# A change to a kernel

A Trainium2 kernel in raw Bass. Each change is traced through the code before it is run; then its result is given, and at the end why.

## The kernel

This version passes the check below. Parts that the changes do not touch are left out, as marked.

~~~python
from contextlib import ExitStack
import numpy as np
import concourse.bass as bass
from concourse import mybir
P = 128
F32 = mybir.dt.float32
F32R = mybir.dt.float32r
BF16 = mybir.dt.bfloat16
I32 = mybir.dt.int32
U32 = mybir.dt.uint32
ALU = mybir.AluOpType
ACT = mybir.ActivationFunctionType
AX = mybir.AxisListType
T, D = 2048, 256
KD = D // P
# ... lines 16 to 18 left out
PAD = 4
EPS = 1e-5
HA, HV, TAPS = 6, 64, 4
# ... lines 22 to 25 left out
HB, HD = 16, 16
# ... lines 27 to 30 left out
STK = 3 * HD
# ... lines 32 to 34 left out
def now(it, k=1, n=1):
    return (it + 1) * n + k
def before(it, k=1, n=1):
    return it * n + k
def build(nc, t, out):
    ctx = ExitStack()
    with ctx:
        def sb(name, shape, dt=F32):
            return ctx.enter_context(nc.sbuf_tensor(name, shape, dt))
        def sem(name):
            return ctx.enter_context(nc.semaphore(name))
# ... lines 46 to 50 left out
        xTh = sb("xTh", [P, KD, PAD + T], F32R)
        xTl = sb("xTl", [P, KD, PAD + T], F32R)
        xTf = sb("xTf", [P, KD, 2, CH])
        xn = sb("xn", [P, T // P, XW])
        stats = sb("stats", [P, TPC, 6])
# ... lines 56 to 58 left out
        minus_half = sb("minus_half", [P, 32])
        ident = sb("ident_sb", [P, P])
# ... lines 61 to 65 left out
        def xcols(it, t0=0, n=TPC):
# ... lines 67 to 111 left out
        def tail_pe(pe, tl, it):
            pe.wait_ge(tl.xn_ready, now(it + tl.turn0, TPC, TPC))
            for k in range(KD):
                for i in range(TPC):
                    last = pe.transpose(psY[:, k, i * P:(i + 1) * P], xn[:, it * TPC + i, k * P:(k + 1) * P], ident[:])
            last.then_inc(tl.xT_ready, 1)
        def tail_act(act, tl, it):
            act.wait_ge(tl.xT_ready, now(it + tl.turn0))
            act.activation(xTh[:, :, bass.ds(it * CH + tl.base, CH)], psY[:], ACT.Copy).then_inc(tl.xh_ready, 1)
        def tail_rows_act(act, tl, it):
            act.wait_ge(tl.xT_ready, now(it + tl.turn0))
            act.activation(xTf[:, :, it % 2], psY[:], ACT.Copy).then_inc(tl.xh_ready, 1)
# ... lines 124 to 126 left out
        recurrence(nc, t, x, xn, xTh, xTl, xTf, yT, psY, bank, t0, tl, credit, tail_stats_dve, tail_xn_dve, tail_split_dve,
                   tail_pool, tail_pe, tail_act, tail_rows_act, early_sem, ident, minus_half, m, consts_in, x_chunk)
        nc.clear_and_free_semaphores(early_sems)
        nc.all_engine_barrier()
        ffn_sems = {}
        stored = sem("stored")
        common = (x, xn, xTh, xTl, xTf, stats, meanvar, vareps, rstd, minus_half, bank, sem)
# ... lines 134 to 140 stand in the diff
    return [p // 32 if u == 0 else 4 + (p % 64) // 32 for p in range(P)]
def recurrence(nc, t, x, xn, xTh, xTl, xTf, yT, psY, bank, t0, tl, credit, tail_stats_dve, tail_xn_dve, tail_split_dve,
               tail_pool, tail_pe, tail_act, tail_rows_act, osem, ident, minus_half, m, consts_in, x_chunk):
    ctx = ExitStack()
    with ctx:
        def sb(name, shape, dt=F32):
            return ctx.enter_context(nc.sbuf_tensor(name, shape, dt))
        sem = osem
# ... lines 149 to 246 left out
        with nc.Block() as block:
            @block.sync
            def _(sp):
                def rows(c):
                    tiles = slice(c * TPC, (c + 1) * TPC)
# ... lines 252 to 271 left out
            def _(pe):
# ... lines 273 to 275 left out
                def angles(it, u):
# ... lines 277 to 279 left out
                    for j in range(TAPS):
                        for k in range(KD):
                            cols = bass.ds(it * CH + PAD - TAPS + 1 + j, CH)
                            for wt, xx in ((wfh, xTh), (wfl, xTh), (wfh, xTl)):
                                last = pe.matmul(psV[:, u], wt[:, k, j, u * P:(u + 1) * P], xx[:, k, cols],
# ... lines 285 to 288 left out
                def project(it, dst, wh, wl, c0, c1):
                    n = 0
                    for k in range(KD):
                        cols = bass.ds(it * CH + PAD, CH)
                        for wt, xx in ((wh, xTh), (wl, xTh), (wh, xTl)):
                            last = pe.matmul(dst, wt[:, k, c0:c1], xx[:, k, cols],
# ... lines 295 to 310 left out
                def betas(it):
                    pe.wait_ge(sgl_ready, now(it))
                    for u in range(UNITS):
                        pe.matmul(psB[:, u], sel[:, 2 + u], sgh[:], start=True, stop=False)
                        last = pe.matmul(psB[:, u], sel[:, 2 + u], sgl[:], start=False, stop=True)
                    last.then_inc(beta_ready, 1)
                def alphas(it):
                    pe.wait_ge(o2_ready, before(it, NOUT, NOUT))
                    for u in range(UNITS):
                        pe.matmul(psF[:, u], sel[:, u], sgh[:], start=True, stop=False)
                        last = pe.matmul(psF[:, u], sel[:, u], sgl[:], start=False, stop=True)
                    last.then_inc(alpha_ready, 1)
                def squares(it):
                    if it == 0:
                        pe.wait_ge(gate_in, 16 * len(gate_loads))
                    for g in range(GT):
                        pe.wait_ge(sq_ready, now(it, g + 1, GT))
                        for i in range(TPC):
                            last = pe.matmul(psB[:, 0, i * HA:(i + 1) * HA], sq[:, g, i * P:(i + 1) * P],
# ... lines 330 to 332 left out
                def rms_spread(it, u):
                    pe.wait_ge(rms_ready, now(it, u + 1, NRMS))
                    heads = (4, 5, 4, 5) if u else (0, 1, 2, 3)
                    for i in range(TPC):
                        for j, h in enumerate(heads):
                            last = pe.matmul(psF[32 * j:32 * (j + 1), u, i * P:(i + 1) * P],
# ... lines 339 to 744 left out
        def sb(name, shape, dt=F32):
            return octx.enter_context(nc.sbuf_tensor("f_" + name, shape, dt))
# ... lines 747 to 760 left out
        self.both = sb("both", [P, NE, TPC], BF16)
# ... lines 762 to 767 left out
        self.half = sb("half", [P, 1])
# ... lines 769 to 779 left out
        self.back = nc.dram_tensor("back", (2 * 2 * T, D), F32, kind="Internal").ap()
# ... lines 781 to 804 left out
        rows = self.gu[:].rearrange("p k c -> p (k c)")[:, 0:n * 4 * D]
# ... lines 806 to 823 left out
XW = 272
FILLS = 8
NGRP = T // P // TPC
PART = (17, 22)
NG = sum(PART)
YB = 4
# ... lines 830 to 838 left out
    earlier = ORDER[:ORDER.index((kind, i))]
# ... lines 840 to 846 left out
def tile_no(turn, j):
    return turn * NG + j
def uses(n, i, ring):
    return (n - 1 - i) // ring + 1 if n > i else 0
# ... lines 851 to 857 left out
        mm = pe.matmul(dst[:, 0:NE], xT[:, k, b // TPC % 2, b % TPC * P:(b % TPC + 1) * P], m.r_raw[:, k], start=k == 0, stop=k == KD - 1)
# ... lines 859 to 878 left out
        mm = pe.matmul(dst[:, NE * TPC:COUNTS], m.ones[:], m.both[:, :, i], start=i == 0, stop=i == TPC - 1, skip_group_check=True)
# ... lines 880 to 885 left out
        self.dve, self.m, self.turn, self.g, self.n = dve, m, turn, g, 0
# ... lines 887 to 949 left out
class Table:
    def __init__(self, dve, m, turn, part):
        self.dve, self.m, self.turn, self.part, self.n = dve, m, turn, part, 0
# ... lines 953 to 956 left out
    def tiles(self):
        dve, m = self.dve, self.m
        half = P / 2 - 0.5
        self.step(dve.tensor_tensor(m.cnt[:], m.next[:], m.first_row[:], ALU.subtract))
        self.step(dve.tensor_scalar(m.tiles_e[:], m.cnt[:], half if self.part else -half, 1.0 / P, ALU.add, ALU.mult))
        self.step(dve.tensor_scalar(m.tiles_e[:], m.tiles_e[:], MAGIC, -MAGIC, ALU.add, ALU.add))
        if self.part:
            self.step(dve.tensor_copy(m.next[:], m.first_row[:]))
            self.step(dve.tensor_tensor(m.tiles_e[:], m.tiles_e[:], m.done[:], ALU.subtract))
            self.step(dve.tensor_tensor(m.weight[:, 0:NE - 1], m.done[:, 0:NE - 1], m.done[:, 1:NE], ALU.subtract))
            self.step(dve.tensor_copy(m.weight[:, NE - 1:NE], m.done[:, NE - 1:NE]))
            self.step(dve.tensor_tensor(m.weight[:], m.weight[:], m.tiles_e[:], ALU.add))
# ... lines 969 to 977 left out
    def rows(self):
# ... lines 979 to 1007 left out
def experts(nc, m, x, xn, xTh, xTl, xTf, stats, meanvar, vareps, rstd, minus_half, bank, osem, sems, ident, last, lead=None,
            out=None, stored=None):
    G, G0 = NG, PART[0]
# ... lines 1011 to 1014 left out
    turn = int(last)
    g3 = NGRP - 1
    ctx = ExitStack()
    def sem(name):
        if name not in sems:
            sems[name] = osem("f_" + name)
        return sems[name]
    with ctx:
        def sb(name, shape, dt=F32):
            return ctx.enter_context(nc.sbuf_tensor(f"f{turn + 1}_{name}", shape, dt))
# ... lines 1025 to 1033 left out
        back = sb("back", [P, NGRP, 2, TPC, D]) if last else None
# ... lines 1035 to 1040 left out
        dn_done, y_done = sem("dn"), sem("y")
        aimed = sem("aimed")
        y_out = [sem(f"y_out{i}") for i in range(YB)]
        back_in = [[sem(f"back_in{g}{e}") for e in range(2)] for g in range(NGRP)]
        mix_done, x_new = sem("mix"), sem("x_new")
        def tiles(j):
            return tile_no(turn, j)
# ... lines 1048 to 1050 left out
        with nc.Block() as block:
            @block.sync
            def _(sp):
# ... lines 1054 to 1066 left out
                def bring(g):
                    if g == 0:
                        for r in range(YB):
                            sp.wait_ge(y_out[r], 16 * uses(tile_no(turn, G), r, YB))
                    for e in range(2):
                        r0 = (2 * turn + e) * T + g * TPC * P
                        sp.dma_start(back[:, g, e], m.back[r0:r0 + TPC * P].rearrange("(b p) d -> p b d", p=P))\
                          .then_inc(back_in[g][e], 16)
                for s in range(-3, STEPS):
                    if 0 <= s + 3 < G:
# ... lines 1077 to 1082 stand in the diff
                    for g in range(NGRP):
                        sp.wait_ge(mix_done, g + 1)
# ... lines 1085 to 1088 left out
            def _(pool):
                def send_back(j):
                    g = tiles(j)
                    pool.wait_ge(y_done, g + 1)
                    pool.wait_ge(aimed, 3 * (g + 1))
                    pool.indirect_dma_start(m.back, bass.IndirectOffsetOnAxis(target[:, g % AR:g % AR + 1], 0),
                                            yout[:, g % YB], None, bounds_check=2 * 2 * T - 1, oob_is_err=False).then_inc(y_out[g % YB], 16)
                for j in range(G):
                    send_back(j)
                    if 0 <= j - SEND_AT < len(SENDS):
                        pool_scatter(pool, m, xn, turn, g3, *SENDS[j - SEND_AT])
                    if not last and j >= LEAD_FROM and j % 2 == 0 and (j - LEAD_FROM) // 2 < lead["pads"]:
                        lead["pad"](pool, (j - LEAD_FROM) // 2)
                def first_rows(g):
                    pool.wait_ge(back_in[g][0], 16)
                    pool.tensor_tensor(xgrp(g), xgrp(g), back[:, g, 0].rearrange("p b d -> p (b d)"), ALU.add).then_inc(x_new, 1)
                if last:
# ... lines 1106 to 1112 stand in the diff
                    g = tiles(j)
                    pe.wait_ge(x_in[g % XB], 16 * (g // XB + 1))
                    pe.wait_ge(xt_done, g)
                    for k in range(KD):
                        mm = pe.transpose(psX[:, k * P:(k + 1) * P], xin[:, g % XB, k * P:(k + 1) * P], ident[:])
                    mm.then_inc(tx_done, 1)
                offset = {}
                def gate_up(j):
                    g = tiles(j)
# ... lines 1122 to 1141 left out
                def down(j):
# ... lines 1143 to 1147 left out
                    if g >= 2:
                        pe.wait_ge(y_done, g - 1)
# ... lines 1150 to 1155 left out
                for s in range(STEPS):
                    if s < G:
# ... lines 1158 to 1160 left out
                    if 0 <= s - 1 < G:
                        hid_transposed(s - 1)
                    if s + 1 < G:
# ... lines 1164 to 1169 stand in the diff
                    g = tiles(j)
                    act.wait_ge(tx_done, g + 1)
                    if g >= 2:
                        act.wait_ge(gu_done, g - 1)
                    act.activation(xt[:, g % 2], psX[:, 0:D], ACT.Copy).then_inc(xt_done, 1)
                def silu(j):
                    g = tiles(j)
# ... lines 1177 to 1180 left out
                def y_copy(j):
# ... lines 1182 to 1184 left out
                    if g >= YB:
                        act.wait_ge(y_out[g % YB], 16 * (g // YB))
                    act.activation(yout[:, g % YB], psY[:, g % 2, 0:D], ACT.Copy, scale=share[:, g % AR:g % AR + 1])\
                       .then_inc(y_done, 1)
                x_out(0)
                for s in range(STEPS):
                    if s < G:
                        silu(s)
                    if s + 1 < G:
                        x_out(s + 1)
                    if 0 <= s - 2 < G:
# ... lines 1196 to 1201 stand in the diff
                    g, r = tiles(j), tiles(j) % AR
                    row = xin[:, g % XB]
# ... lines 1204 to 1206 left out
                    if g >= AR:
                        dve.wait_ge(y_done, g - AR + 1)
                        dve.wait_ge(y_out[g % YB], 16 * (g // YB - 1))
# ... lines 1210 to 1212 left out
                    dve.scalar_tensor_tensor(share[:, r:r + 1], second[:, r:r + 1], row[:, X_TANH:X_TANH + 1],
                                             row[:, X_SHARE:X_SHARE + 1], ALU.mult, ALU.add).then_inc(aimed, 1)
                    dve.scalar_tensor_tensor(target[:, r:r + 1], second[:, r:r + 1], float(T),
                                             row[:, X_TOKEN:X_TOKEN + 1], ALU.mult, ALU.add).then_inc(aimed, 1)
                def hidden(j):
# ... lines 1218 to 1221 left out
                    dve.tensor_tensor(hid[:, g % 2], act_g[:, g % 2], psG[:, g % 2, FH:2 * FH], ALU.mult).then_inc(hid_done, 1)
# ... lines 1223 to 1236 left out
                for s in range(STEPS):
# ... lines 1238 to 1246 left out
                    if s == RANKS_AT + 1:
                        group.difference()
                        group.payload(xn)
                    if s == RANKS_AT + 4:
                        table.tiles()
                    if s == RANKS_AT + 5:
# ... lines 1253 to 1258 stand in the diff
def host_inputs(a):
    ev = np.arange(HV // 2) * 2
# ... lines 1261 to 1305 left out
def attention(nc, t, routing, x, xn, xTh, xTl, xTf, stats, meanvar, vareps, rstd, minus_half, bank, sem, ident):
    NB = T // P
    NHC = NB // 2
    RING = 6
# ... lines 1310 to 1317 left out
    if True:
        def sb(name, shape, dt=F32):
            return ctx.enter_context(nc.sbuf_tensor("b_" + name, shape, dt))
# ... lines 1321 to 1333 left out
        QS = sb("QS", [P, SLOTS, RING * P], F32R)
        KS = sb("KS", [P, SLOTS, RING * P], F32R)
# ... lines 1336 to 1386 left out
        def ring(n):
            return slice((n % RING) * P, (n % RING + 1) * P)
        def ring2(hc):
# ... lines 1390 to 1396 stand in the diff
        psU = [psY, psX]
        u_in = [[sem(f"u_in{r}{e}") for e in range(2)] for r in range(BR)]
        u_zero, u_first, u_mixed = sem("u_zero"), sem("u_first"), sem("u_mixed")
# ... lines 1400 to 1405 stand in the diff
        PROJ = {}
        for hc in range(1, NHC):
            PROJ[2 * hc - 2, 0] = ("lat", hc)
# ... lines 1409 to 1424 left out
        def stack_q(sp, hc):
            sp.wait_ge(ql_done, hc + 1)
            if hc < RING // 2:
                sp.wait_ge(q_pads, 2 * (hc + 1))
            if hc >= 3:
# ... lines 1430 to 1436 stand in the diff
            sp.wait_ge(kl_done, hc + 1)
            if hc < RING // 2:
                sp.wait_ge(k_pads, 2 * (hc + 1))
            if hc >= 3:
# ... lines 1441 to 1447 stand in the diff
            n = 0
            for k in range(KD):
                for w, xx in ((wh, xTh), (wl, xTh), (wh, xTl)):
# ... lines 1451 to 1456 left out
        def project_task(pe, what, hc):
            dst = landing(what, hc)
            if what == "lat":
                pe.wait_ge(u_xl, hc + 1)
# ... lines 1461 to 1509 left out
        def first_queries(pe, g):
            pe.wait_ge(wl_done, 2)
            mm = project(pe, landing("q", 0)[:, g * 2 * P:(g + 1) * 2 * P], "bq", g * P, (g + 1) * P, 0)
            if g == KD - 1:
                mm.then_inc(q_ready, 1)
        def high_task(act, what, hc):
            if what == "lat":
                act.wait_ge(lat_ready, hc + 1)
                if hc > 0:
                    act.wait_ge(v_ready, hc)
                act.activation(lath[:], psJ[0:LAT, 0:2 * P], ACT.Copy).then_inc(lath_done, 1)
            elif what == "q":
                act.wait_ge(q_ready, hc + 1)
                if hc > 0:
                    act.wait_ge(q_in[(hc - 1) % 2], halves(hc - 1))
                act.activation(qh[:].rearrange("p k c -> p (k c)"), landing(what, hc), ACT.Copy).then_inc(qh_done, 1)
            elif what == "k":
                act.wait_ge(k_ready, hc + 1)
                if hc > 0:
                    act.wait_ge(k_in[(hc - 1) % 2], halves(hc - 1))
                act.activation(kh[:].rearrange("p k c -> p (k c)"), psJ, ACT.Copy).then_inc(kh_done, 1)
            else:
                act.wait_ge(v_ready, hc + 1)
                if hc == 0:
                    act.wait_ge(v_ones, 1)
                if hc >= 3:
                    act.wait_ge(pv_done, quad(2 * hc - 4, NQUAD))
                r = 2 * hc % RING
                act.activation(V[:, r:r + 2, :, 0:HD],
                               landing(what, hc).rearrange("p (j h d) -> p j h d", j=2, d=HD), ACT.Copy).then_inc(v_done, 1)
        def low_task(dve, what, hc):
            if what == "lat":
                dve.wait_ge(lath_done, hc + 1)
                dve.tensor_tensor(latl[:], psJ[0:LAT, 0:2 * P], lath[:].bitcast(F32), ALU.subtract).then_inc(latl_done, 1)
            elif what == "q":
                dve.wait_ge(qh_done, hc + 1)
                dve.tensor_tensor(ql[:].rearrange("p k c -> p (k c)"), landing(what, hc),
                                  qh[:].rearrange("p k c -> p (k c)").bitcast(F32), ALU.subtract).then_inc(ql_done, 1)
            elif what == "k":
                dve.wait_ge(kh_done, hc + 1)
                dve.tensor_tensor(kl[:].rearrange("p k c -> p (k c)"), psJ,
                                  kh[:].rearrange("p k c -> p (k c)").bitcast(F32), ALU.subtract).then_inc(kl_done, 1)
        def load_weights(sp):
# ... lines 1553 to 1564 left out
        pads = [(QS, 0.0, q_pads), (KS, 1.0, k_pads)]
        pads = [(dst, r, hc, value, signal) for hc in range(RING // 2) for dst, value, signal in pads for r in (32, 96)]
        def pad(pool, i):
            dst, r, hc, value, signal = pads[i]
            pool.memset(dst[r:r + 32, :, ring2(hc)].bitcast(F32), value).then_inc(signal, 1)
        def padded(pool):
            for _, signal in ((QS, q_pads), (KS, k_pads)):
                pool.wait_ge(signal, 2 * (RING // 2))
        def weights_high(act):
            for i, n in enumerate(shapes):
                act.wait_ge(w_in[n], 16)
                act.activation(wh[n][:], raw[n], ACT.Copy).then_inc(wh_done, 1)
        def weights_low(dve):
            for i, n in enumerate(shapes):
                dve.wait_ge(wh_done, i + 1)
                dve.tensor_tensor(wl[n][:], raw[n], wh[n][:].bitcast(F32), ALU.subtract).then_inc(wl_done, 1)
            dve.wait_ge(wl_done, 5)
        def masks(dve):
            dve.memset(V[:], 1.0).then_inc(v_ones, 1)
            dve.memset(KP[:].bitcast(F32), 0.0).then_inc(kp_zero, 1)
            dve.memset(KPT[:].bitcast(F32), 0.0).then_inc(kp_zero, 1)
            dve.memset(VP[:], 0.0).then_inc(vp_zero, 1)
            dve.wait_ge(mask_in, 32)
# ... lines 1588 to 1595 stand in the diff
        prob = sb("prob", [P, 2, 2, 2 * 2 * P])
        pp = sb("pp", [P, 2 * P])
# ... lines 1598 to 1611 stand in the diff
                def max_rows(n):
                    sp.wait_ge(nmt_done, n + 1)
                    for half in range(2):
# ... lines 1615 to 1637 stand in the diff
                        max_rows(n - 1)
                    hc = n // 2 + 1
                    if hc < NHC and n % 2 == 0:
                        stack_q(sp, hc)
                        stack_k(sp, hc)
                    if n == NB - 1:
                        sp.wait_ge(v_done, NHC)
                        for hc in (NHC - 2, NHC - 1):
                            sp.wait_ge(q_in[hc % 2], halves(hc))
                            sp.wait_ge(k_in[hc % 2], halves(hc))
                        m.load_down(sp)
# ... lines 1649 to 1671 stand in the diff
                    r = 64 * half
                    pool.tensor_copy(KP[r:r + STK, :, half * PERSIST:(half + 1) * PERSIST],
                                     KS[r:r + STK, :, 0:PERSIST]).then_inc(kp_done, 1)
                    for i in range(NQUAD):
                        c = (2 * i + half) * PERSIST
                        pool.tensor_copy(KPT[r:r + STK + 1].rearrange("p (g i) c -> p g i c", g=2)[:, :, i, c:c + PERSIST],
                                         KS[r:r + STK + 1].rearrange("p (g i) c -> p g i c", g=2)[:, :, i, 0:PERSIST])\
                            .then_inc(kp_done, 1)
                pool.wait_ge(kp_done, 2 * (NQUAD + 1))
                def rstd_of(b):
                    pool.wait_ge(mv_done, b + 1)
                    pool.tensor_scalar(vareps[:, 0:1], meanvar[:, 0, 1:2], EPS, None, ALU.add).then_inc(ve_done, 1)
                    pool.wait_ge(ve_done, b + 1)
                    pool.wait_ge(xn_done, b)
                    pool.tensor_tensor(rstd[:, 0:1], vareps[:, 0:1], minus_half[:, 0:1], ALU.pow).then_inc(rstd_done, 1)
# ... lines 1687 to 1694 left out
                for n in range(PERIODS):
                    b = n - LEAD
                    for u in range(NSTEP):
                        if 0 <= b < NB and u >= 1:
                            keep(b, u - 1)
                        if (n, u) in SEND:
                            pool_scatter(pool, m, xn, 1, *SEND[n, u])
# ... lines 1702 to 1710 stand in the diff
                    if u == 0:
                        if n % 2 == 0:
# ... lines 1713 to 1729 left out
                    for i in range(2):
                        for half in range(2):
                            rows = slice(64 * half, 64 * half + STK)
# ... lines 1733 to 1756 left out
                def transposed(b, u):
# ... lines 1758 to 1765 left out
                    for i in range(2):
                        for w in range(2):
                            if b == 0 and w == 0:
                                continue
                            for half in range(2):
                                rows = slice(64 * half, 64 * half + 64)
# ... lines 1772 to 1850 left out
                def tail_transposed(b):
# ... lines 1852 to 1855 left out
                    if hc < NHC:
# ... lines 1857 to 1861 left out
                    if 0 <= b - 1 < ROUTED_BLOCKS - 1:
                        pe_block_logits(pe, m, xTf, b - 1, psJ[:, 2 * P:3 * P])
# ... lines 1864 to 1885 stand in the diff
                    for u in range(NSTEP):
# ... lines 1887 to 1911 left out
                            values(b, u - 2)
# ... lines 1913 to 1919 stand in the diff
                            pe.wait_ge(xh_done, ROUTED_BLOCKS)
                            pe.wait_ge(nmt_done, min(n, NB))
                            pe_block_logits(pe, m, xTf, ROUTED_BLOCKS - 1, psJ[:, 2 * P:3 * P])
                        if (n, u) in RANKS:
                            if n // 2 + 1 < NHC:
# ... lines 1925 to 1928 left out
            def _(act):
# ... lines 1930 to 1940 left out
                def expo_persist(b):
                    act.wait_ge(tp_ready, b)
                    act.wait_ge(vp_done, b)
                    act.activation(pp[:], psT[:, 0, 0:2 * P], ACT.Exp, scale=SCALE).then_inc(ep_done, 1)
                def values_out(b):
# ... lines 1946 to 1948 left out
                    act.activation(OT[:], psO, ACT.Copy).then_inc(ot_done, 1)
                def max_out(n):
# ... lines 1951 to 1953 left out
                    act.activation(nmT[:, n % 2], psJ[0:HB, 0:P], ACT.Copy).then_inc(nmt_done, 1)
                def out_high(b):
# ... lines 1956 to 1958 left out
                    act.activation(oTh[:].rearrange("p k c -> p (k c)"), psY[:, 0:D], ACT.Copy).then_inc(oh_done, 1)
                def tail_high(b):
                    act.wait_ge(xT_ready, b + 1)
                    if 0 <= b - 1 < ROUTED_BLOCKS - 1:
# ... lines 1963 to 1988 stand in the diff
                    for u in range(NSTEP):
# ... lines 1990 to 1995 left out
                            values_out(b - 1)
# ... lines 1997 to 2008 stand in the diff
                            out_high(n - 3)
# ... lines 2010 to 2013 left out
                        if (n, u) in RATIOS:
                            act_tanh(act, m, xn, 1, RATIOS[n, u])
            @block.vector
            def _(dve):
# ... lines 2018 to 2041 left out
                def normalize(b):
# ... lines 2043 to 2045 left out
                    dve.reciprocal(rinv[:], o_heads[:, :, HD]).then_inc(ri_done, 1)
                    dve.wait_ge(ri_done, b + 1)
                    dve.tensor_tensor(on[:].rearrange("p (h d) -> p h d", d=HD), o_heads[:, :, 0:HD],
                                      rinv[:].unsqueeze(2).broadcast_to([P, HB, HD]), ALU.mult).then_inc(on_done, 1)
                def out_low(b):
                    dve.wait_ge(oh_done, b + 1)
                    dve.tensor_tensor(oTl[:].rearrange("p k c -> p (k c)"), psY[:, 0:D],
                                      oTh[:].rearrange("p k c -> p (k c)").bitcast(F32), ALU.subtract).then_inc(ol_done, 1)
                def add_and_stats(b):
                    dve.wait_ge(y_ready, b + 1)
                    dve.tensor_tensor(xblk(b), psY[:, D:2 * D], xblk(b), ALU.add).then_inc(x_new, 1)
                    dve.wait_ge(x_new, b + 1)
                    dve.bn_stats(stats[:, 0, :], xblk(b)).then_inc(st_done, 1)
# ... lines 2059 to 2061 left out
                    dve.bn_aggr(meanvar[:, 0, :], stats[:, 0, :]).then_inc(mv_done, 1)
                def tail_norm(b):
                    dve.wait_ge(rstd_done, b + 1)
                    if b > 0:
# ... lines 2066 to 2111 stand in the diff
                    b = n - LEAD
                    for u in range(NSTEP):
# ... lines 2114 to 2130 left out
                        if u == 3 and (n, 2) in PROJ:
                            low_task(dve, *PROJ[n, 2])
                        if u == 4:
                            if 0 <= n - 3 < NB:
                                out_low(n - 3)
# ... lines 2136 to 2146 stand in the diff
                            group.compare()
                        if (n, u) in CHOOSE:
# ... lines 2149 to 2152 left out
                        if (n, u) in WEIGH:
                            group.difference()
                            group.payload(xn)
# ... lines 2156 to 2183 left out
~~~

## The check

Each version is built for the chip and then run in the instruction-level simulator with its race detector on. The run must end, and the outputs must be finite and agree with the reference within bounds. A version can fail by a data race, a semaphore race, a deadlock, NaN or inf, wrong values, a read of memory that it has not written, or a refusal by the build. The simulator fills memory that was never written with NaN and refuses most reads of bytes that still belong to an earlier tile. The race detector takes semaphore waits and drains, with what follows from them, as order. Queue order serves between TensorE's matmuls and transposes, except in the row-tile case below; on another engine it does not order a compute instruction's write after an earlier compute instruction's read, whatever the distance. It also counts as data races, when nothing orders them, two engines on one PSUM bank and 32-partition quadrant, reads included; two matmuls from different row tiles of one tiling mode into one bank and quadrant; and two Pool instructions in which different Q7 cores both read or both write the same 16 partitions, the cores being counted from each operand's start partition. A wait on an engine's compute instruction covers its earlier compute instructions. Most reads of SBUF or PSUM bytes last written under another tensor's name are refused, padding included.

## Change 1, to the kernel above

~~~diff
--- before.py
+++ after.py
@@ -134,7 +134,7 @@
         m.down.close()
         lead, periods = attention(nc, t, m, *common, ident)
         experts(nc, m, *common, ffn_sems, ident, last=False, lead=lead)
-        periods(ffn_sems)
+        periods()
         experts(nc, m, *common, ffn_sems, ident, last=True, out=out, stored=stored)
         m.down.close()
 def heads_of_tile(u):
@@ -1077,6 +1077,10 @@
                         load(s + 3)
                     if s == LEAD_FROM and not last:
                         lead["load_weights"](sp)
+                if not last:
+                    for r in range(YB):
+                        sp.wait_ge(y_out[r], 16 * uses(tile_no(turn, G), r, YB))
+                    lead["sp"](sp)
                 if last:
                     for g in range(NGRP):
                         bring(g)
@@ -1106,7 +1110,7 @@
                     for g in range(NGRP):
                         first_rows(g)
                 else:
-                    lead["padded"](pool)
+                    lead["pool"](pool)
             @block.tensor
             def _(pe):
                 def x_transposed(j):
@@ -1164,6 +1168,9 @@
                         x_transposed(s + 1)
                     if 0 <= s - 2 < G:
                         down(s - 2)
+                if not last:
+                    pe.wait_ge(y_done, tiles(G))
+                    lead["pe"](pe)
             @block.scalar
             def _(act):
                 def x_out(j):
@@ -1196,6 +1203,8 @@
                         y_copy(s - 2)
                     if s == RANKS_AT + 2:
                         act_tanh(act, m, xn, turn, g3)
+                if not last:
+                    lead["act"](act)
             @block.vector
             def _(dve):
                 def aim(j):
@@ -1253,6 +1262,8 @@
                         table.experts()
                     if s == RANKS_AT + 6:
                         table.rows()
+                if not last:
+                    lead["dve"](dve)
                 if last:
                     for g in range(NGRP):
                         second_rows(g)
@@ -1390,7 +1401,7 @@
             return slice((2 * hc % RING) * P, (2 * hc % RING + 2) * P)
         def xblk(b):
             return x[:, b * D:(b + 1) * D]
-        BR = 4
+        BR = 5
         FIRST_PAIRS = 3
         PAIRS = {(0, 1): 3, (0, 3): 4, (1, 0): 5, (1, 3): 6, (2, 0): 7}
         back = routing.gu_as_pairs(BR)
@@ -1400,6 +1411,9 @@
         u_st, u_mean, u_neg, u_ve = sem("u_st"), sem("u_mean"), sem("u_neg"), sem("u_ve")
         u_rs, u_off = sem("u_rs"), sem("u_off")
         u_xn, u_xT, u_xh, u_xl = sem("u_xn"), sem("u_xT"), sem("u_xh"), sem("u_xl")
+        u_pooled = sem("u_pooled")
+        u_mv, u_var = sb("u_mv", [P, 2, 2, 2]), sb("u_var", [P, 2])
+        u_rstd, u_shift = sb("u_rstd", [P, 2, 2]), sb("u_shift", [P, 2, 2])
         NSTEP = NQUAD + 1
         PERIODS = NB + 4
         QUAD_AT = {0: 0, 1: 1, 3: 2, 4: 3}
@@ -1430,7 +1444,7 @@
                 sp.wait_ge(t_ready, quad(2 * hc - 5, NQUAD))
             for half in range(2):
                 for blk, src in enumerate((qh, ql, qh)):
-                    rows = slice(64 * half + HD * blk, 64 * half + HD * blk + HD)
+                    rows = slice(64 * half + blk, 64 * half + STK, 3)
                     sp.dma_start(QS[rows, :, ring2(hc)].bitcast(F32),
                                  src[64 * half:64 * half + 64].bitcast(F32)).then_inc(q_in[hc % 2], 16)
         def stack_k(sp, hc):
@@ -1441,7 +1455,7 @@
                 sp.wait_ge(t_ready, quad(2 * hc - 4, NQUAD))
             for half in range(2):
                 for blk, src in enumerate((kh, kh, kl)):
-                    rows = slice(64 * half + HD * blk, 64 * half + HD * blk + HD)
+                    rows = slice(64 * half + blk, 64 * half + STK, 3)
                     sp.dma_start(KS[rows, :, ring2(hc)].bitcast(F32),
                                  src[64 * half:64 * half + 64].bitcast(F32)).then_inc(k_in[hc % 2], 16)
         def project(pe, dst, name, c0, c1, hc):
@@ -1588,8 +1602,135 @@
             dve.tensor_copy(maskT[:], maskf).then_inc(masks_done, 1)
             dve.tensor_copy(eye[:], ident[:]).then_inc(masks_done, 1)
             dve.tensor_copy(eye8[:], ident[:, 0:PERSIST].unsqueeze(1).broadcast_to([P, HB // 2, PERSIST])).then_inc(masks_done, 1)
-        lead = dict(load_weights=load_weights, pad=pad, pads=len(pads), padded=padded)
-    def periods(ffn_sems):
+        def xpair(p):
+            return x[:, 2 * p * D:(2 * p + 2) * D]
+        def pair_cols(p):
+            return slice(2 * p * P, (2 * p + 2) * P)
+        def pair_turned(p):
+            return psU[p % 2].rearrange("p (k c) -> p k c", k=KD)
+        def pair_back(p, e):
+            return back[:, p % BR, e].rearrange("p b d -> p (b d)")
+        def bring(sp, p):
+            if p >= BR:
+                sp.wait_ge(u_mixed, p - BR + 1)
+            for e in range(2):
+                r0 = e * T + 2 * p * P
+                sp.dma_start(back[:, p % BR, e], m.back[r0:r0 + 2 * P].rearrange("(b p) d -> p b d", p=P))\
+                  .then_inc(u_in[p % BR][e], 16)
+        def pair_first(pool, p):
+            pool.wait_ge(u_in[p % BR][0], 16 * (p // BR + 1))
+            pool.tensor_tensor(xpair(p), xpair(p), pair_back(p, 0), ALU.add).then_inc(u_first, 1)
+        def pair_second(pool, p):
+            pool.wait_ge(u_first, p)
+            pool.wait_ge(u_in[p % BR][1], 16 * (p // BR + 1))
+            pool.tensor_tensor(xpair(p), xpair(p), pair_back(p, 1), ALU.add).then_inc(u_pooled, 1)
+        def pair_deviation(pool, p):
+            pool.wait_ge(u_mean, 2 * (p + 1))
+            pool.tensor_scalar(u_var[:], u_mv[:, p % 2, :, 1], EPS, None, ALU.add).then_inc(u_ve, 1)
+            pool.wait_ge(u_ve, p + 1)
+            if p >= 2:
+                pool.wait_ge(u_xn, 2 * (p - 1))
+            pool.tensor_tensor(u_rstd[:, p % 2], u_var[:], minus_half[:, 0:2], ALU.pow).then_inc(u_rs, 1)
+            pool.wait_ge(u_rs, p + 1)
+            pool.wait_ge(u_neg, p + 1)
+            pool.tensor_tensor(u_shift[:, p % 2], u_rstd[:, p % 2], u_mv[:, p % 2, :, 0], ALU.mult).then_inc(u_off, 1)
+        def pair_transposed(pe, p):
+            if p >= 2:
+                pe.wait_ge(u_xl, p - 1)
+            for i in range(2):
+                pe.wait_ge(u_xn, 2 * p + i + 1)
+                for k in range(KD):
+                    mm = pe.transpose(pair_turned(p)[:, k, i * P:(i + 1) * P], xn[:, 2 * p + i, k * P:(k + 1) * P], ident[:])
+            mm.then_inc(u_xT, 1)
+        def pair_norm(act, p):
+            act.wait_ge(u_off, p + 1)
+            for i in range(2):
+                act.activation(xn[:, 2 * p + i, 0:D], xblk(2 * p + i), ACT.Identity, bias=u_shift[:, p % 2, i:i + 1],
+                               scale=u_rstd[:, p % 2, i:i + 1]).then_inc(u_xn, 1)
+        def pair_high(act, p):
+            act.wait_ge(u_xT, p + 1)
+            act.activation(xTh[:, :, pair_cols(p)], pair_turned(p), ACT.Copy).then_inc(u_xh, 1)
+        def mixed(dve, p):
+            if p == 0:
+                dve.wait_ge(u_in[0][0], 16)
+                dve.tensor_tensor(xpair(0), xpair(0), pair_back(0, 0), ALU.add).then_inc(u_zero, 1)
+                dve.wait_ge(u_zero, 1)
+            else:
+                dve.wait_ge(u_first, p)
+            dve.wait_ge(u_in[p % BR][1], 16 * (p // BR + 1))
+            dve.tensor_tensor(xpair(p), xpair(p), pair_back(p, 1), ALU.add).then_inc(u_mixed, 1)
+        def pair_stats(dve, p):
+            if p <= FIRST_PAIRS:
+                dve.wait_ge(u_mixed, p + 1)
+            else:
+                dve.wait_ge(u_pooled, p - FIRST_PAIRS)
+            for i in range(2):
+                dve.bn_stats(stats[:, 2 * (p % 2) + i, :], xblk(2 * p + i)).then_inc(u_st, 1)
+            dve.wait_ge(u_st, 2 * (p + 1))
+            if p >= 2:
+                dve.wait_ge(u_off, p - 1)
+            for i in range(2):
+                dve.bn_aggr(u_mv[:, p % 2, i, :], stats[:, 2 * (p % 2) + i, :]).then_inc(u_mean, 1)
+            dve.wait_ge(u_mean, 2 * (p + 1))
+            dve.tensor_scalar(u_mv[:, p % 2, :, 0], u_mv[:, p % 2, :, 0], -1.0, None, ALU.mult).then_inc(u_neg, 1)
+        def pair_low(dve, p):
+            dve.wait_ge(u_xh, p + 1)
+            dve.tensor_tensor(xTl[:, :, pair_cols(p)], pair_turned(p), xTh[:, :, pair_cols(p)].bitcast(F32),
+                              ALU.subtract).then_inc(u_xl, 1)
+        def lead_sp(sp):
+            for p in range(NHC):
+                bring(sp, p)
+            stack_k(sp, 0)
+        def lead_pool(pool):
+            for p in range(1, FIRST_PAIRS + 1):
+                pair_first(pool, p)
+                pair_deviation(pool, p - 1)
+            pair_first(pool, FIRST_PAIRS + 1)
+            pair_second(pool, FIRST_PAIRS + 1)
+            pair_deviation(pool, FIRST_PAIRS)
+            padded(pool)
+        def lead_pe(pe):
+            pair_transposed(pe, 0)
+            project_task(pe, "lat", 0)
+            first_queries(pe, 0)
+            project_task(pe, "k", 0)
+            first_queries(pe, 1)
+            pair_transposed(pe, 1)
+            project_task(pe, "v", 0)
+            pair_transposed(pe, 2)
+        def lead_act(act):
+            weights_high(act)
+            pair_norm(act, 0)
+            pair_high(act, 0)
+            pair_norm(act, 1)
+            high_task(act, "lat", 0)
+            high_task(act, "k", 0)
+            high_task(act, "q", 0)
+            pair_high(act, 1)
+            stack_q(act, 0)
+            pair_norm(act, 2)
+            high_task(act, "v", 0)
+            pair_high(act, 2)
+            pair_norm(act, 3)
+        def lead_dve(dve):
+            weights_low(dve)
+            masks(dve)
+            mixed(dve, 0)
+            pair_stats(dve, 0)
+            mixed(dve, 1)
+            pair_stats(dve, 1)
+            mixed(dve, 2)
+            pair_low(dve, 0)
+            mixed(dve, 3)
+            low_task(dve, "lat", 0)
+            pair_stats(dve, 2)
+            low_task(dve, "k", 0)
+            low_task(dve, "q", 0)
+            pair_low(dve, 1)
+            pair_stats(dve, 3)
+            pair_low(dve, 2)
+        lead = dict(load_weights=load_weights, pad=pad, pads=len(pads), sp=lead_sp, pool=lead_pool, pe=lead_pe, act=lead_act, dve=lead_dve)
+    def periods():
         early.close()
         routing.open_down(nc, 1)
         OT = sb("OT", [P, NQUAD * P])
@@ -1598,14 +1739,6 @@
         rinv = sb("rinv", [P, HB])
         on = sb("on", [P, D])
         oTh, oTl = sb("oTh", [P, KD, P], F32R), sb("oTl", [P, KD, P], F32R)
-        u_mv, u_var = sb("u_mv", [P, 2, 2, 2]), sb("u_var", [P, 2])
-        u_rstd, u_shift = sb("u_rstd", [P, 2, 2]), sb("u_shift", [P, 2, 2])
-        def xpair(p):
-            return x[:, 2 * p * D:(2 * p + 2) * D]
-        def pair_cols(p):
-            return slice(2 * p * P, (2 * p + 2) * P)
-        def pair_turned(p):
-            return psU[p % 2].rearrange("p (k c) -> p k c", k=KD)
         with nc.Block() as block:
             @block.sync
             def _(sp):
@@ -1615,23 +1748,6 @@
                         row = 64 * half + 3 * HD
                         sp.dma_start(QS[row:row + 1, :, ring(n)].bitcast(F32),
                                      nmT[half * SLOTS:(half + 1) * SLOTS, n % 2].bitcast(F32)).then_inc(nm_in[n % 2], 16)
-                def bring(p):
-                    if p >= BR:
-                        sp.wait_ge(u_mixed, p - BR + 1)
-                    for e in range(2):
-                        r0 = e * T + 2 * p * P
-                        sp.dma_start(back[:, p % BR, e], m.back[r0:r0 + 2 * P].rearrange("(b p) d -> p b d", p=P))\
-                          .then_inc(u_in[p % BR][e], 16)
-                for r in range(YB):
-                    sp.wait_ge(ffn_sems[f"y_out{r}"], 16 * uses(NG, r, YB))
-                for p in range(BR):
-                    bring(p)
-                for p in range(BR, FIRST_PAIRS + 2):
-                    bring(p)
-                stack_k(sp, 0)
-                stack_q(sp, 0)
-                for p in range(FIRST_PAIRS + 2, NHC):
-                    bring(p)
                 persistent_values(sp)
                 for n in range(PERIODS):
                     if 0 <= n - 1 < NB:
@@ -1649,23 +1765,6 @@
                         m.load_up(sp)
             @block.gpsimd
             def _(pool):
-                def first_rows(p):
-                    pool.wait_ge(u_in[p % BR][0], 16 * (p // BR + 1))
-                    pool.tensor_tensor(xpair(p), xpair(p), back[:, p % BR, 0].rearrange("p b d -> p (b d)"), ALU.add).then_inc(u_first, 1)
-                def pair_deviation(p):
-                    pool.wait_ge(u_mean, 2 * (p + 1))
-                    pool.tensor_scalar(u_var[:], u_mv[:, p % 2, :, 1], EPS, None, ALU.add).then_inc(u_ve, 1)
-                    pool.wait_ge(u_ve, p + 1)
-                    if p >= 2:
-                        pool.wait_ge(u_xn, 2 * (p - 1))
-                    pool.tensor_tensor(u_rstd[:, p % 2], u_var[:], minus_half[:, 0:2], ALU.pow).then_inc(u_rs, 1)
-                    pool.wait_ge(u_rs, p + 1)
-                    pool.wait_ge(u_neg, p + 1)
-                    pool.tensor_tensor(u_shift[:, p % 2], u_rstd[:, p % 2], u_mv[:, p % 2, :, 0], ALU.mult).then_inc(u_off, 1)
-                for p in range(1, FIRST_PAIRS + 2):
-                    first_rows(p)
-                    pair_deviation(p - 1)
-                pool.wait_ge(u_off, FIRST_PAIRS + 1)
                 pool.wait_ge(k_in[0], 96)
                 pool.wait_ge(kp_zero, 2)
                 for half in range(2):
@@ -1702,9 +1801,10 @@
                         if u == 1 and 0 <= n - 4 < NB:
                             rstd_of(n - 4)
                         if (n, u) in PAIRS and PAIRS[n, u] + 1 < NHC:
-                            pair_deviation(PAIRS[n, u] + 1)
+                            pair_deviation(pool, PAIRS[n, u] + 1)
                         if (n, u) in PAIRS and PAIRS[n, u] + 2 < NHC:
-                            first_rows(PAIRS[n, u] + 2)
+                            pair_first(pool, PAIRS[n, u] + 2)
+                            pair_second(pool, PAIRS[n, u] + 2)
             @block.tensor
             def _(pe):
                 def scores(n, u):
@@ -1864,22 +1964,6 @@
                     for k in range(KD):
                         mm = pe.transpose(psJ[:, k * P:(k + 1) * P], xn[:, b, k * P:(k + 1) * P], ident[:])
                     mm.then_inc(xT_ready, 1)
-                def pair_transposed(p):
-                    if p >= 2:
-                        pe.wait_ge(u_xl, p - 1)
-                    for i in range(2):
-                        pe.wait_ge(u_xn, 2 * p + i + 1)
-                        for k in range(KD):
-                            mm = pe.transpose(pair_turned(p)[:, k, i * P:(i + 1) * P], xn[:, 2 * p + i, k * P:(k + 1) * P], ident[:])
-                    mm.then_inc(u_xT, 1)
-                pair_transposed(0)
-                project_task(pe, "lat", 0)
-                first_queries(pe, 0)
-                project_task(pe, "k", 0)
-                first_queries(pe, 1)
-                pair_transposed(1)
-                project_task(pe, "v", 0)
-                pair_transposed(2)
                 pe.wait_ge(masks_done, 3)
                 for n in range(PERIODS):
                     b = n - LEAD
@@ -1913,7 +1997,7 @@
                         if (n, u) in PROJ:
                             project_task(pe, *PROJ[n, u])
                         if (n, u) in PAIRS:
-                            pair_transposed(PAIRS[n, u])
+                            pair_transposed(pe, PAIRS[n, u])
                         if u == 1 and 0 <= n - 1 < NB:
                             max_transposed(n - 1)
                         if (n, u) == LATE_LOGITS:
@@ -1963,26 +2047,6 @@
                         act_block_logits(act, m, b - 1, psJ[:, 2 * P:3 * P])
                     act.activation(xTf[:, :, b // TPC % 2, b % TPC * P:(b % TPC + 1) * P],
                                    psJ[:, 0:D].rearrange("p (k c) -> p k c", k=KD), ACT.Copy).then_inc(xh_done, 1)
-                def pair_norm(p):
-                    act.wait_ge(u_off, p + 1)
-                    for i in range(2):
-                        act.activation(xn[:, 2 * p + i, 0:D], xblk(2 * p + i), ACT.Identity, bias=u_shift[:, p % 2, i:i + 1],
-                                       scale=u_rstd[:, p % 2, i:i + 1]).then_inc(u_xn, 1)
-                def pair_high(p):
-                    act.wait_ge(u_xT, p + 1)
-                    act.activation(xTh[:, :, pair_cols(p)], pair_turned(p), ACT.Copy).then_inc(u_xh, 1)
-                weights_high(act)
-                pair_norm(0)
-                pair_high(0)
-                pair_norm(1)
-                high_task(act, "lat", 0)
-                high_task(act, "k", 0)
-                high_task(act, "q", 0)
-                pair_high(1)
-                pair_norm(2)
-                high_task(act, "v", 0)
-                pair_high(2)
-                pair_norm(3)
                 turned = None
                 for n in range(PERIODS):
                     b = n - LEAD
@@ -1997,12 +2061,12 @@
                         if u == 4 and 0 <= n - 4 < NB:
                             tail_high(n - 4)
                         if turned is not None and turned + 1 < NHC:
-                            pair_norm(turned + 1)
+                            pair_norm(act, turned + 1)
                         turned = PAIRS.get((n, u))
                         if (n, u) in PROJ:
                             high_task(act, *PROJ[n, u])
                         if turned is not None:
-                            pair_high(turned)
+                            pair_high(act, turned)
                         if u == 1 and 0 <= n - 1 < NB:
                             max_out(n - 1)
                         if u == 3 and 0 <= n - 3 < NB:
@@ -2066,46 +2130,6 @@
                         dve.wait_ge(xT_ready, b)
                     dve.tensor_scalar(xn[:, b, 0:D], xblk(b), meanvar[:, 0, 0:1], rstd[:, 0:1], ALU.subtract, ALU.mult)\
                        .then_inc(xn_done, 1)
-                def mixed(p):
-                    if p == 0:
-                        dve.wait_ge(u_in[0][0], 16)
-                        dve.tensor_tensor(xpair(0), xpair(0), back[:, 0, 0].rearrange("p b d -> p (b d)"), ALU.add).then_inc(u_zero, 1)
-                        dve.wait_ge(u_zero, 1)
-                    else:
-                        dve.wait_ge(u_first, p)
-                    dve.wait_ge(u_in[p % BR][1], 16 * (p // BR + 1))
-                    dve.tensor_tensor(xpair(p), xpair(p), back[:, p % BR, 1].rearrange("p b d -> p (b d)"), ALU.add).then_inc(u_mixed, 1)
-                def pair_stats(p):
-                    dve.wait_ge(u_mixed, p + 1)
-                    for i in range(2):
-                        dve.bn_stats(stats[:, 2 * (p % 2) + i, :], xblk(2 * p + i)).then_inc(u_st, 1)
-                    dve.wait_ge(u_st, 2 * (p + 1))
-                    if p >= 2:
-                        dve.wait_ge(u_off, p - 1)
-                    for i in range(2):
-                        dve.bn_aggr(u_mv[:, p % 2, i, :], stats[:, 2 * (p % 2) + i, :]).then_inc(u_mean, 1)
-                    dve.wait_ge(u_mean, 2 * (p + 1))
-                    dve.tensor_scalar(u_mv[:, p % 2, :, 0], u_mv[:, p % 2, :, 0], -1.0, None, ALU.mult).then_inc(u_neg, 1)
-                def pair_low(p):
-                    dve.wait_ge(u_xh, p + 1)
-                    dve.tensor_tensor(xTl[:, :, pair_cols(p)], pair_turned(p), xTh[:, :, pair_cols(p)].bitcast(F32),
-                                      ALU.subtract).then_inc(u_xl, 1)
-                weights_low(dve)
-                masks(dve)
-                mixed(0)
-                pair_stats(0)
-                mixed(1)
-                pair_stats(1)
-                pair_low(0)
-                mixed(2)
-                low_task(dve, "lat", 0)
-                pair_stats(2)
-                low_task(dve, "k", 0)
-                low_task(dve, "q", 0)
-                pair_low(1)
-                mixed(3)
-                pair_stats(3)
-                pair_low(2)
                 dve.memset(pp[:], 0.0).then_inc(pp_zero, 1)
                 turned = None
                 for n in range(PERIODS):
@@ -2136,11 +2160,10 @@
                             if (n, u) in PROJ:
                                 low_task(dve, *PROJ[n, u])
                         if turned is not None:
-                            pair_low(turned)
+                            pair_low(dve, turned)
                         turned = PAIRS.get((n, u))
                         if turned is not None and turned + 1 < NHC:
-                            mixed(turned + 1)
-                            pair_stats(turned + 1)
+                            pair_stats(dve, turned + 1)
                         if (n, u) in COMPARE:
                             group = Routing(dve, m, 1, COMPARE[n, u])
                             group.logits_taken()
~~~

### Trace

1. Hunks in order.
- Driver: `periods()` loses its argument.
- Experts SP: waits on `y_out[r]`, then `lead["sp"]`, when `not last`.
- Experts Pool: `lead["pool"]` replaces `lead["padded"]`.
- Experts PE: `wait_ge(y_done, tiles(G))`, then `lead["pe"]`.
- Experts ACT and DVE: `lead["act"]`, `lead["dve"]` appended.
- `BR` 4 to 5: slots of `back`, semaphores `u_in[r][e]`.
- New semaphore `u_pooled`; `u_mv`, `u_var`, `u_rstd`, `u_shift` allocated earlier.
- `stack_q`, `stack_k`: destination rows become `slice(64*half+blk, 64*half+STK, 3)`.
- Helpers moved out of `periods`; new `pair_second`; `pair_stats` waits on `u_pooled` for p > 3; `lead_sp` brings all 8 pairs; `stack_q(act, 0)` is issued from ACT.
- `periods`: the prologues are removed from SP, Pool, PE, ACT and DVE; Pool runs `pair_second`; the DVE loop drops `mixed`.

2. Who increments `u_mixed`? Only `mixed`, called in `lead_dve` for p = 0, 1, 2, 3. The loop call is removed, so the final value is 4. NHC = 16/2 = 8. `bring` waits for p = 5, 6, 7 on `u_mixed >= p - BR + 1` = 1, 2, 3. All three values are reached, so SP cannot hang there.

3. Slot reuse of `back` with BR = 5. Pair 5 goes to slot 0, pair 6 to slot 1, pair 7 to slot 2.
- Slot 0 is read by `mixed(0)` alone, both halves, on DVE. `u_mixed >= 1` comes from the second add and covers the first.
- Slot 1 half 0 is read by `pair_first(1)` on Pool. `mixed(1)` waits `u_first >= 1` before incrementing, so `u_mixed >= 2` covers both readers.
- Slot 2 closes in the same way through `u_first >= 2` and `u_mixed >= 3`.
- Slots 3 and 4 are filled once.
- `u_in[0][e]` reaches 16 for pair 0 and 32 for pair 5. The second DMA is issued only after `u_mixed >= 1`, which follows both waits for 16, so one DMA is in flight per semaphore.

4. Counts of `u_first` and `u_pooled`. `pair_first` runs for p = 1..4 in `lead_pool`, and for p = 5, 6, 7 at PAIRS values 3, 4, 5, so `u_first` equals p after pair p. `pair_second(p)` waits `u_first >= p`, which orders the same-engine read after write. `u_pooled` counts 1 for p = 4 up to 4 for p = 7, and `pair_stats` waits `p - 3` = 1..4. These agree.

5. Is there a cycle inside the lead? Pool: first(1), dev(0), first(2), dev(1), first(3), dev(2), first(4), second(4), dev(3).
- DVE `mixed(2)` needs first(2), behind dev(0), which needs stats(0), already issued.
- `mixed(3)` needs first(3), behind dev(1), which needs stats(1); the `u_xn` wait starts at p = 2.
- `pair_low(0)` needs ACT `pair_high(0)`, which needs only norm(0) and transpose(0).
- ACT `stack_q(act, 0)` waits `ql_done >= 1` and `q_pads >= 2`. `low_task q` stands before `pair_low(1)` and needs only `qh_done`, raised earlier on ACT. The pads come from the Pool experts loop.
- dev(2) needs `u_xn >= 2` and stats(2), which follows `low_task lat` and waits `u_off >= 1`. Both are available.
- dev(3) needs `u_xn >= 4` (norm(1)) and stats(3), which waits `u_off >= 2`. `pair_low(2)` needs `pair_high(2)`, behind norm(2) and transpose(2), which waits `u_xl >= 1`.

Every wait is met by an instruction that does not depend on it.

6. Periods. At (0,1), turned = 3: DVE stats(4) needs `u_pooled >= 1` (lead) and `u_off >= 3`. Pool dev(4) follows, then first(5) and second(5). Stats(5) at (0,3) needs `u_pooled >= 2`, raised at (0,1). Stats(7) at (1,3) needs 4, raised at (1,0). The chain runs forward.

7. The removed `pool.wait_ge(u_off, FIRST_PAIRS + 1)`. It now has a block boundary in its place. The next write of `u_var`, in dev(4), follows `pool.wait_ge(u_rs, 4)` of dev(3), which closes the write after read. `u_rstd[:, 0]` is guarded by `u_xn >= 6`, and `u_mv` by `dve.wait_ge(u_off, p - 1)`.

8. Interleaved rows. With STK = 48, blk 0 writes rows 0, 3, …, 45, blk 1 rows 1, …, 46, blk 2 rows 2, …, 47: 16 rows each, a partition of 0..47. Q and K use the same permutation and keep the pairs (qh,kh), (ql,kh), (qh,kl), so the contraction over `rows` is unchanged. Row 48 (`max_rows`) is untouched, and the KP and KPT copies take rows 0..48 whole. The DMA now steps three partitions in dim 0. The Trainium skill, "DMA: Bandwidth & Descriptors", says the partition comes from dim 0 and forbids partition steps only in later dims; the one-row step rule is stated for compute engines. A refusal remains possible but is not shown.

9. Pads against the DMA: rows 32..63 are memset, then rows 32..47 overwritten; `q_pads`/`k_pads >= 2` still precede the DMA on either issuing engine. `q_in[0]` takes six DMAs from ACT, and hc = 2 issues from SP in the next block. A plain DMA from ACT is legal.

10. The lead now shares a block with the experts tail, which removes a block boundary between them.
- `back` aliases the `gu` weights, read by PE `gate_up`. SP waits for all `y_out`, which follow `y_done`, then `down`, then the earlier matmuls. `m.back` is likewise fully scattered.
- PSUM: the first lead PE write follows `y_done >= 39`, the last `y_copy` on ACT. That covers the ACT reads of `psX`, `psY` and `psG`. DVE `hidden(38)` reading `psG` precedes `down(38)` through `hid_done`, by lines 1122 to 1141, which are left out.
- `weights_low` and `masks` run after the DVE experts steps. They write attention tensors allocated before the experts call, so the experts tensors do not overlap them.

11. Does `pair_norm(0)` overwrite `xn[:, 0:2, 0:D]` while `pool_scatter` DMAs of turn 0 still read `xn`? The chain to `pair_norm` is `u_off`, `u_mean`, `u_mixed`, `u_in`, SP's `y_out` waits, the last `y_copy`, PE, and `pe.wait_ge(x_in…)` for tile 38. The loads of part 1 read the scattered rows and so have to follow the scatter semaphores; those waits (1054 to 1066) are left out. By the printed chain, everything a load waited on precedes the `xn` write. `stats` and `x` writes sit behind the same `u_in` waits.

12. Space. The four `u_*` tensors total under 100 bytes per partition. `gu_as_pairs(5)` takes 5·4·256 = 5120 elements of `gu`, against 4096 before; the shape of `gu` is left out. `early.close()` runs after the lead. The `u_*` tensors are allocated at lines 1415 and 1416; where `early` is opened is left out.

13. Weighing. No count disagrees, no cycle appears, and the row permutation preserves values. The open risks lie in unprinted lines or builder behaviour: the stepped partition slice, the size of `gu`, and the scatter-to-`xn` order. The riskiest new access is `bring` writing `back` over the `gu` weights inside the experts block, closed by `sp.wait_ge(y_out[r], 16 * uses(tile_no(turn, G), r, YB))`. The forecast is a pass.

Verdict before the run: it passes the check (chance of passing: 62 in 100).

### Result

The version failed with a data race.

~~~text
RaceCondition: Serialization hazard (Pool instruction with Q7 core 0 writing SBUF partitions 32-47 then Pool instruction with Q7 core 2 writing SBUF partitions 32-47): the earlier instruction is Pool instruction #124 and engine Pool is only synchronized with Pool instructions through #72 when the current instruction issues; two Q7 cores both reading, or both writing, the same 16 SBUF partitions at the same time can corrupt data and hang the Pool engine (seen on trn2 hardware). Make the Pool engine wait for the earlier instruction's completion before it issues the current one.
Earlier instruction:
I-2819 :  PL Memset out=[dt.float32@b_KS_set+197120:[[6144, 32], [768, 8], [1, 256]]] mode=Const constant=1065353216  update:S[b_k_pads]++1
Current instruction:
I-2852 :  PL TensorTensor wait:S[u_in10]>=16 out=[dt.float32@x_tok_set+512:[[4096, 128], [1, 512]]] in=[dt.float32@x_tok_set+512:[[4096, 128], [1, 512]], dt.float32@f_wgu_set+1024:[[5632, 128], [1, 512]]] op=AluOpType.add  update:S[u_first]++1
~~~

## Trying a fix

The message names `Memset` #124 on `b_KS_set`, raising `b_k_pads`, and `TensorTensor` I-2852, waiting on `u_in10`. Offset 197120 is 32 * 6144 + 512: the `pad` for r = 32, hc = 2. Cores count from the start partition, so core 0 of the memset and core 2 of the 128-partition add in `pair_first(pool, 1)` both write 32-47. `u_in10` counts a DMA, and Pool knows its own work only through #72. Change 1 replaced the closing `lead["padded"](pool)` with `lead["pool"](pool)`, where `padded(pool)` runs last. A repair can wait for both pad counts before the first add; one call at the head of `lead_pool` covers all twelve pads. At the other end, change 1 dropped `pool.wait_ge(u_off, FIRST_PAIRS + 1)` between the last 128-partition operation and the KP copies starting at partition 64; that wait goes where `padded(pool)` stood.

~~~diff
--- before.py
+++ after.py
@@ -1683,4 +1683,5 @@
             stack_k(sp, 0)
         def lead_pool(pool):
+            padded(pool)
             for p in range(1, FIRST_PAIRS + 1):
                 pair_first(pool, p)
@@ -1689,5 +1690,5 @@
             pair_second(pool, FIRST_PAIRS + 1)
             pair_deviation(pool, FIRST_PAIRS)
-            padded(pool)
+            pool.wait_ge(u_off, FIRST_PAIRS + 1)
         def lead_pe(pe):
             pair_transposed(pe, 0)
~~~

The waits for 6 on `q_pads` and `k_pads` count memsets that Pool has already issued, so they cannot deadlock, and they order all twelve pads before the first add. `u_off` reaches 4 with `pair_deviation(pool, 3)`, so the closing wait ends too. No space is added. What remains is a fault hidden behind the first: the scatter reads of `xn`, stepped DMA rows, or left-out Pool work beside the new `pair_second`. A pass is likelier than not. Chance of passing: 77 in 100.

The patched version passed the check.

The run confirms that the moved `padded(pool)` closes the reported hazard; the patched version was not run on a chip. The patch cures the fault. The closing `u_off` wait was not tested alone: as step 7 says, a block boundary already stands before the KP copies, so it likely adds order that is not needed.

## Why change 1 failed

The check's Q7 rule decides: cores count from each operand's start partition, and a semaphore wait on the earlier instruction's completion, or a drain, must separate two Pool instructions in which different cores both read or both write the same 16 partitions. Before the change, `lead["padded"](pool)` closed the experts Pool queue ahead of all the adds in `periods`. The Trainium skill, "GPSIMD Engine Reference", agrees that consecutive Pool instructions are no barrier between cores; the message reports corruption and hangs on trn2. A chip run: not run.

The trace in hindsight. Step 1 noted "`lead["pool"]` replaces `lead["padded"]`", and no step followed the wait that moved. Step 5 listed the Pool order from "first(1)" to "dev(3)" and left out `padded(pool)` at its end. Step 9, "Pads against the DMA", tested the memsets only against `stack_q` and `stack_k`. Step 10 examined the shared block without the Pool neighbours of `pair_first(pool, 1)`. That Pool instructions on different tensors cannot conflict was assumed unchecked. Step 13 placed the open risks "in unprinted lines or builder behaviour" and called `bring` the riskiest new access; both were wrong, since the fault lay in printed Pool code.

The printed code showed it: `pad` starts at partition 32 or 96, `xpair` at partition 0, and `pair_first` waits only on `u_in`.

In step 8 the KP copy takes rows 0..47 and only the KPT copy takes rows 0..48, which changes nothing here. The open risks of step 13 all stand in the patched version, which passes the check; the message gives an `f_wgu` row of 5632 elements, enough for 5120.

To carry over. When a change moves a Pool wait or appends Pool work to an existing queue, compare the start partitions of the operands that the new Pool instruction and the earlier unfinished ones both read, or both write. If the counting gives the same 16 partitions to different cores, look for a completion wait or a drain between them, even across different tensors.
